# A change to a kernel

A Trainium2 kernel in raw Bass for eight cores. Each change is traced through the code before it is run; then its result is given, and at the end why.

## The inputs

From the reference program:

~~~python
kernel_name = 'mk_decoder_preln_d1_seqx_r8_e34ec3'
~~~

The reference program's inputs, by name, type and shape, before any split over the cores:

~~~text
x: float32 [16, 128, 256]
ctx_512: float32 [16, 128, 64]
L0_attn_W_qkv: float32 [256, 3072]
L0_attn_W_out: float32 [2048, 256]
L0_attn_s: float32 [1, 8, 4]
L0_xattn_Wq: float32 [2048, 256]
L0_xattn_w_kc_q: float32 [16, 128, 192]
L0_xattn_w_kc_kv: float32 [16, 128, 64]
L0_xattn_W_qr: float32 [16, 192, 64]
L0_xattn_W_kr: float32 [16, 64, 64]
L0_xattn_Wo: float32 [256, 2048]
L0_ffn_router_w: float32 [8, 256]
L0_ffn_norm_w: float32 [256]
L0_ffn_gate_w: float32 [8, 256, 128]
L0_ffn_up_w: float32 [8, 256, 128]
L0_ffn_down_w: float32 [8, 128, 256]
~~~

## The kernel

This version passes the check below. Parts that the changes do not touch are left out, as marked.

~~~python
import numpy as np
import concourse.bass as bass
from concourse import mybir
from contextlib import ExitStack
F32 = mybir.dt.float32
F32R = mybir.dt.float32r
I32 = mybir.dt.int32
ALU = mybir.AluOpType
ACT = mybir.ActivationFunctionType
AX = mybir.AxisListType
NCORES = 8
BATCHES = 16
NB = BATCHES // NCORES
P = 128
D = 256
DC = D // P
HD = 64
# ... lines 18 to 20 left out
SU, CU = 4, 2
SELF = NB * SU
UNITS = SELF + NB * CU
NSTAGE = 6
# ... lines 25 to 64 stand in the diff
def decoder_layer(nc, x, ctx, wqkv, wout, sink, wqr_t, wkr_t, wkcq_t, wq, wkckv, wo_t, router, norm_w,
                  experts, ident, mask, rope, rope_c, tri, out):
    with ExitStack() as stack:
        def sb(name, shape, dt=F32):
            return stack.enter_context(nc.sbuf_tensor(name, shape, dt))
        def sem(name):
            return stack.enter_context(nc.semaphore(name))
        def bank(name):
            return stack.enter_context(nc.psum_tensor(name, [P, 512], F32))
        def over(name, shape, dt, host, skip):
# ... lines 75 to 81 stand in the diff
        wout_sb = [sb(f"wout_{x}", [P, 16, D], F32R) for x in ("hi", "lo")]
        wqr_sb = sb("wqr_sb", [96, 2, 16, HD])
# ... lines 84 to 93 left out
        mask_sb = sb("mask_sb", [P, P])
# ... lines 95 to 100 stand in the diff
        router_f = sb("router_f", [P, DC, 8])
        router_w = [sb(f"router_w_{x}", [P, DC, 8], F32R) for x in ("hi", "lo")]
        tri_sb = sb("tri_sb", [P, 8, 8])
        X = sb("X", [P, NB, D])
# ... lines 105 to 111 stand in the diff
        ln_rs = [sb(f"ln_rs{part}", [P, NB, 2]) for part in range(3)]
        ln_also = [sb(f"ln_also{part}", [P, NB]) for part in range(3)]
# ... lines 114 to 128 stand in the diff
        table_keeper = sb("table_keeper", [P, 1])
        neg_peak, row_sum, inv_sum = [sb(name, [P, 4, 8]) for name in ("neg_peak", "row_sum", "inv_sum")]
        probs_t = [sb(f"probs_t{j}", [P, 512]) for j in range(2)]
        head_out = [[sb(f"head_out{i}_{x}", [P, 4, P], F32R) for x in ("hi", "lo")] for i in range(2)]
# ... lines 133 to 147 left out
        y_ps = bank("y_ps")
        ld_x, ld_const, ld_ident, ld_ctx = sem("ld_x"), sem("ld_const"), sem("ld_ident"), sem("ld_ctx")
        ld_rope = sem("ld_rope")
        ld_stage = [sem(f"ld_stage{i}") for i in range(NSTAGE)]
        ld_wkcq = [sem(f"ld_wkcq{v}") for v in range(2)]
        ld_wq = [sem(f"ld_wq{half}") for half in range(2)]
# ... lines 154 to 165 stand in the diff
        inv_ready, normed, last_normed = [sem(x) for x in ("inv_ready", "normed", "last_normed")]
        p_turned, p_t0_ready, p_t1_ready = sem("p_turned"), sem("p_t0_ready"), sem("p_t1_ready")
        pv_done, o_hi, o_ready, o_used = sem("pv_done"), sem("o_hi"), sem("o_ready"), sem("o_used")
        g_done, g_out, b_done, b_out = sem("fold_g_done"), sem("fold_g_out"), sem("fold_b_done"), sem("fold_b_out")
# ... lines 170 to 177 left out
        gate_tanh, silu_ready, gates_weighed = sem("gate_tanh"), sem("silu_ready"), sem("gates_weighed")
        hidden_first, hidden_ready = sem("hidden_first"), sem("hidden_ready")
        h_turned, h_t_hi, h_t_ready = sem("h_turned"), sem("h_t_hi"), sem("h_t_ready")
        down_done, y_added = sem("down_done"), sem("y_added")
# ... lines 182 to 196 stand in the diff
        def proj_bank(*item):
            return proj_ps[BANKS.index(item) % 2]
        def wait_turn_bank(pe, *item):
            i = TURNS.index(item) - 2
            if i < 0:
                return
# ... lines 203 to 212 stand in the diff
                pe.wait_ge(p_t1_ready, which + 1)
            elif kind == "kv":
                pe.wait_ge(kv_ready, which + 1)
            else:
                pe.wait_ge(h_t_ready, which + 1)
        def wait_proj_bank(pe, *item):
            i = BANKS.index(item) - 2
# ... lines 220 to 229 stand in the diff
                pe.wait_ge(free, which + 1)
        def hidden_there(i):
            return (hidden_first, i + 1) if i < 2 else (hidden_ready, i - 1)
        def gate_bank(i):
            return proj_bank("gate", i) if i % 2 == 0 else score_ps[0]
        def up_bank(i):
# ... lines 236 to 247 stand in the diff
            return n == 0 or last_of_batch(n - 1)
        def scaled_here(part, b):
            return part == 1 and b == 0
# ... lines 251 to 258 left out
        def nothing():
            pass
        block = stack.enter_context(nc.Block())
# ... lines 262 to 279 stand in the diff
            load_chunk(2, wqkv[:, 2])
            for k in range(3, NPROJ):
# ... lines 282 to 286 left out
            sp.dma_start(ctx_sb[:], ctx.rearrange("b l d -> l b d")).then_inc(ld_ctx, 16)
            sp.dma_start(rope_c_sb[:], rope_c).then_inc(ld_ctx, 16)
            for dst, src in ((router_sb, router), (norm_sb, norm_w), (tri_sb, tri)):
# ... lines 290 to 302 stand in the diff
            sp.dma_start(wkckv_sb[:], wkckv).then_inc(ld_wkckv, 16)
# ... lines 304 to 310 left out
        def _(pe):
            def turn(dst, src):
                return nc.tensor.transpose(dst, src, ident_sb[:])
            def accumulate(ps, pairs, start, stop, left_lo, between=nothing, right_lo=None):
                for i, (left, right) in enumerate(pairs):
                    nc.tensor.matmul(ps, left[0], right[0], start=start and i == 0, stop=False)
                    if right_lo is None:
                        nc.tensor.matmul(ps, left[0], right[1], start=False, stop=False)
                if right_lo is not None:
                    pe.wait_ge(*right_lo)
                    for left, right in pairs:
                        nc.tensor.matmul(ps, left[0], right[1], start=False, stop=False)
                between()
                pe.wait_ge(*left_lo)
                for i, (left, right) in enumerate(pairs):
                    last = nc.tensor.matmul(ps, left[1], right[0], start=False, stop=stop and i == len(pairs) - 1)
                return last
            def turn_norm(k):
                pe.wait_ge(xn_ready, k + 1)
                if k < 2 * NB:
                    wait_turn_bank(pe, "ln", k)
                else:
                    pe.wait_ge(x_added, k - NB + 1)
                ps = norm_bank(k)
# ... lines 335 to 373 stand in the diff
                if n:
# ... lines 375 to 501 left out
            def logits(b):
                pe.wait_ge(xn_t_ready, 2 * NB + b + 1)
                pe.wait_ge(rw_ready, 4)
                accumulate(y_ps[:, 0:8],
                           [([t[:, c, :] for t in xn_t[b]], [w[:, c, :] for w in router_w]) for c in range(DC)],
                           True, True, (xn_t_ready, 2 * NB + b + 1)).then_inc(logit_done, 1)
            def experts_gate(b, half):
                i, cols = 2 * b + half, slice(half * 512, (half + 1) * 512)
# ... lines 510 to 516 stand in the diff
                else:
# ... lines 518 to 541 left out
            def experts_out(b, half, between=nothing):
# ... lines 543 to 548 left out
                accumulate((pv_ps, y_ps)[b][:, 0:D],
# ... lines 550 to 589 stand in the diff
                    turn_norm(2)
                if n == 9:
                    weigh_values(7)
                if n in (6, 8, 9):
# ... lines 594 to 601 stand in the diff
                    project_out(n - 3)
# ... lines 603 to 643 left out
        def _(dve):
# ... lines 645 to 673 left out
            def also(part, seqs):
                nc.vector.tensor_scalar(ln_also[part][:, seqs], ln_rs[part][:, seqs, 0], ALSO_TIMES[part], None,
                                        ALU.mult).then_inc(scale_ready, 1)
            def first_norms():
# ... lines 678 to 683 left out
                for b in range(NB):
# ... lines 685 to 691 stand in the diff
                dve.wait_ge(o_used, (SU * (i + 1)) if i < NB else SELF + CU * (i - NB + 1))
                nc.vector.tensor_tensor(X[:, b, :], y_ps[:, 0:D], X[:, b, :], ALU.add).then_inc(x_added, 1)
# ... lines 694 to 719 left out
            def steps_of(chain, count):
# ... lines 721 to 757 stand in the diff
                    dve.wait_ge(p_turned, 2 * (n - 3))
                b = batch_of(n)
# ... lines 760 to 766 stand in the diff
                    for i in range(4):
                        h = 4 * half + i
# ... lines 769 to 775 stand in the diff
# ... lines 776 to 780 left out
            def inverse_sums(n, half=0):
                buf, heads = n % 4, heads_in(n, half)
# ... lines 783 to 798 left out
            def take_heads(n):
                dve.wait_ge(o_hi, n + 1)
                hi, lo = head_out[n % 2]
                low_half(flat(lo), pv_ps[:], flat(hi)).then_inc(o_ready, 1)
            def fold_b_out(v):
# ... lines 804 to 811 stand in the diff
                nc.vector.tensor_copy(fold_a[:, :, 2 * t:2 * t + 2, :],
                                      proj_bank("a", t)[:].rearrange("p (c i k) -> p c i k", c=DC, i=2))\
                    .then_inc(a_out, 1)
            def fold_n_out(t):
                dve.wait_ge(n_hi, t + 1)
                hi, lo = [flat(w)[:, t * 512:(t + 1) * 512] for w in fold_n]
# ... lines 818 to 827 left out
            def router(b):
# ... lines 829 to 841 left out
                own = r_log[:, :, None].to_broadcast([P, 8, 8])
                nc.vector.tensor_tensor(r_gt[:], other, own, ALU.is_gt)
                yield from step(nc.vector.tensor_tensor(r_eq[:], other, own, ALU.is_equal))
# ... lines 845 to 851 stand in the diff
# ... lines 852 to 883 left out
            def take_hidden(b, half):
                dve.wait_ge(h_t_hi, 2 * b + half + 1)
                hi, lo = hidden_t[half]
# ... lines 887 to 891 left out
# ... lines 892 to 910 stand in the diff
                if n and n != 7:
# ... lines 912 to 925 stand in the diff
# ... lines 926 to 964 left out
        def _(act):
# ... lines 966 to 1007 stand in the diff
                nc.scalar.activation(k_t[b][:, 0, :], turn_bank("kv", b)[:, 0:P], ACT.Copy).then_inc(kv_ready, 1)
# ... lines 1009 to 1059 left out
            def router_exp(b):
                act.wait_ge(r_arg_ready, b + 1)
# ... lines 1062 to 1068 stand in the diff
                                     scale=ln_also[2][:, b:b + 1]).then_inc(gate_tanh, 1)
# ... lines 1070 to 1082 left out
            def take_hidden(b, half):
# ... lines 1084 to 1086 left out
                    act.wait_ge(down_done, i - 1)
# ... lines 1088 to 1113 stand in the diff
                    if n >= 2 and n not in (3, 7, 9):
                        take_weights(n - 2)
                    if n == 9:
                        take_heads(7)
                        fold_n_out(2)
                    if n == 7:
                        take_latent_queries(1)
# ... lines 1121 to 1130 stand in the diff
                    take_weights(n - 2, both=True)
                if n == 7:
# ... lines 1133 to 1140 stand in the diff
                    fold_a_out(2)
# ... lines 1142 to 1177 left out
        def _(pool):
            def normalise(n):
                for half in range(halves_of(n)):
                    pool.wait_ge(inv_ready, parts_done(n, half))
                    heads = heads_in(n, half)
                    if n == UNITS - 1 and half == 1:
                        heads = slice(4, 6)
                    count = heads.stop - heads.start
# ... lines 1186 to 1201 stand in the diff
                nc.gpsimd.tensor_tensor(lo, landing(k)[0], hi.bitcast(F32), ALU.subtract)\
                    .then_inc(split_lo(k)[0], 1)
# ... lines 1204 to 1211 left out
            def rotate_latents():
# ... lines 1213 to 1220 left out
                for side in range(2):
                    nc.gpsimd.tensor_tensor(latents[:, :, side, 0:half], ctx_cos[:, :, 0:half], ctx_sb[:, :, half:HD],
                                            ALU.add)
# ... lines 1224 to 1240 stand in the diff
                    rotate_latents()
# ... lines 1242 to 1250 left out
    rope = np.stack([np.stack([cos, cos], 1), np.stack([-sin, sin], 1)], 1)
# ... lines 1252 to 1265 left out
    wqkv = banks.reshape(DC, P, NPROJ, 512).transpose(1, 2, 0, 3).reshape(P, NPROJ, 1024)
    wout = L0_attn_W_out.reshape(4, 2, 4, HD, D).transpose(0, 2, 1, 3, 4).reshape(2048, D)
    sink = L0_attn_s.reshape(4, 2, 4).transpose(0, 2, 1).reshape(32)
    rope, rope_c = _rope_tables()
# ... lines 1270 to 1295 left out
    split = {"x", "ctx"}
# ... lines 1297 to 1307 left out
~~~

## The check

Each version is built for the chip and then run in the instruction-level simulator with its race detector on. The run must end, and the outputs must be finite and agree with the reference within bounds. A version can fail by a data race, a semaphore race, a deadlock, NaN or inf, wrong values, a read of memory that it has not written, or a refusal by the build. The simulator fills memory that was never written with NaN and refuses most reads of bytes that still belong to an earlier tile.

## Change 1, to the kernel above

~~~diff
--- before.py
+++ after.py
@@ -25,40 +25,28 @@
 ROOT_MAGIC = 0x5f3759df
 ALSO_TIMES = [HD ** -0.5, -1.0, 0.5]
 RSTEPS = 8
-WARM = (0, 0)
-PROJ = ["k", "q0", "q1", "q2", "q3", "v"]
+PROJ = ["k", "q0", "v", "q1", "q2", "q3"]
 ROPED = ["k", "q0", "q1", "q2", "q3"]
-NPROJ, NROPE = len(PROJ), len(ROPED)
-ROPE_BUF = {"k": 0, "q0": 1, "q1": 2, "q2": 0, "q3": 2}
-ROPE_BEFORE = {"k": 3 - NROPE, "q0": 1 - NROPE, "q1": 4 - NROPE, "q2": 0, "q3": 2}
+NPROJ = len(PROJ)
+FIRST_PIECES = [("k", 0), ("k", 1), ("q0", 0), ("q0", 1), ("v", 0)]
+UNIT_PIECES = {0: [("q1", 0), ("q1", 1), ("v", 1)], 1: [("q2", 0), ("q2", 1)], 2: [("q3", 0), ("q3", 1)]}
+PIECES = FIRST_PIECES + [piece for u in range(3) for piece in UNIT_PIECES[u]]
+PARTNER = [row ^ 1 for row in range(32)]
 SPLIT_OUT, SPLIT_FFN, NSPLIT = 6, 10, 16
 EXPERT_ORDER = [4, 5, 0, 1, 2, 3]
 OUT_STEP = {1: 0, 2: 1, 3: 2, 4: 3}
 EXPERT_STEP = {5: [0], 6: [1], 7: [2], 8: [3], 10: [4, 5]}
-def self_inputs(n):
-    b, u = divmod(n, SU)
-    own = lambda *what: [(b, w) for w in what]
-    next_ = lambda *what: [(b + 1, w) for w in what if b + 1 < NB]
-    if n >= SELF:
-        return [], [], []
-    return [(own("q2", "q3") if b == 0 else own("q2"), own("q2"), own("q1")),
-            (own("v") if b == 0 else own("q3", "v"), own("q3"), own("q2")),
-            (next_("k", "q0"), next_("k", "q0"), own("q3")),
-            (next_("q1"), next_("q1"), next_("k", "q0"))][u]
-TURNS = [("ln", 0), ("k", 0), ("q0", 0)]
-BANKS = [("proj", 0, s) for s in range(3)]
+TURNS = [("ln", 0), ("ln", 1), ("rope", 0), ("rs", 0)]
+BANKS = [("proj", *piece) for piece in FIRST_PIECES]
 MID = {3: [("b", 0)], 5: [("at", 1)], 6: [("a", 1)], 7: [("a", 3)], 8: [("n", 0)], 9: [("n", 2)]}
 EARLY = {5: [("a", 0)], 6: [("at", 3)]}
 LATE = {1: [("g", 0)], 2: [("g", 1)], 3: [("b", 1)], 4: [("at", 0)], 5: [("at", 2)], 6: [("a", 2)],
         7: [("cq", 0), ("cq", 1)], 8: [("n", 1)]}
 for _n in range(10):
-    _made, _, _turned = self_inputs(_n)
-    _qk = [(_w, _b) for _b, _w in _turned] + ([("ln", 1)] if _n == 1 else [])
-    _weights = [("p0", _n - 2), ("p1", _n - 2)] if _n >= 2 else []
-    TURNS += _weights + _qk if _n == 3 else _qk + _weights
+    TURNS += [("p0", _n - 2), ("p1", _n - 2)] if _n >= 2 else []
     TURNS += {5: [("kv", 0)], 7: [("ln", 2)], 8: [("kv", 1)]}.get(_n, [])
-    _banks = [("proj", _b, PROJ.index(_w)) for _b, _w in _made]
-    BANKS += _banks[:1] + MID.get(_n, []) + EARLY.get(_n, []) + _banks[1:] + LATE.get(_n, [])
+    BANKS += [("proj", *_piece) for _piece in UNIT_PIECES.get(_n, [])]
+    BANKS += MID.get(_n, []) + EARLY.get(_n, []) + LATE.get(_n, [])
 TURNS += [("p0", 8), ("p1", 8), ("ln", 3), ("p0", 9), ("p1", 9), ("p0", 10), ("p1", 10), ("p0", 11), ("p1", 11),
           ("h", 0), ("h", 1), ("h", 2), ("h", 3)]
 BANKS += [("n", 3), ("cq", 3), ("gate", 0), ("up", 0), ("gate", 2), ("up", 2)]
@@ -75,7 +63,7 @@
             return nc.alloc_sbuf_tensor_at(name, shape, dt, offset=nc.lookup_mloc(host).addr + skip)
         stage = [sb(f"stage{i}", [P, 1024]) for i in range(NSTAGE)]
         big_w = [sb(f"big_w_{x}", [P, 6144], F32R) for x in ("hi", "lo")]
-        wqkv_sb = [w[:].rearrange("p (s c n) -> p s c n", s=NPROJ, c=DC) for w in big_w]
+        q_both = over("q_both", [P, SU, NB, 4, P], F32, "big_w_hi", 0)
         gate_sb = [w[:, 0:2048].rearrange("p (c n) -> p c n", c=DC) for w in big_w]
         up_sb = [w[:, 2048:4096].rearrange("p (c n) -> p c n", c=DC) for w in big_w]
         down_sb = [w[:, 4096:6144].rearrange("p (e n) -> p e n", e=8) for w in big_w]
@@ -95,6 +83,8 @@
         no_mask = sb("no_mask", [P, P])
         sink_sb = sb("sink_sb", [P, 32])
         rope_sb = sb("rope_sb", [P, 2, 2, 16])
+        rope_w = sb("rope_w", [P, 2, 2, 32, 2])
+        rope_t = sb("rope_t", [P, 2, P])
         rope_c_sb = sb("rope_c_sb", [P, 2, HD])
         router_sb = sb("router_sb", [P, DC, 8])
         norm_sb = sb("norm_sb", [P, DC])
@@ -105,7 +95,7 @@
         xn_both = sb("xn", [P, 2, D])
         xn = [xn_both[:, i, :] for i in range(2)]
         xn_t = [[sb(f"xn_t{i}_{x}", [P, DC, P], F32R) for x in ("hi", "lo")] for i in range(2)]
-        xn_whole = sb("xn_whole", [P, DC, P])
+        xn_whole = sb("xn_whole", [P, DC, NB, P])
         xn_tf = [over(f"xn_tf{i}", [P, DC, P], F32, f"xn_t{i}_hi", 0) for i in range(2)]
         ln_st = sb("ln_st", [P, 6, 6])
         ln_mv = sb("ln_mv", [P, 6, 2])
@@ -114,15 +104,17 @@
         ln_square = sb("ln_square", [P, NB])
         ln_both = sb("ln_both", [P, NB])
         root = [sb(f"root_{x}", [P, NB]) for x in ("var", "half", "guess", "fix")]
-        q_t = [sb(f"q_t{i}", [P, 4, P]) for i in range(2)]
-        k_t = [sb(f"k_t{i}", [P, SU, P]) for i in range(2)]
+        k_both = sb("k_both", [P, NB, SU, P])
+        k_t = [k_both[:, b] for b in range(NB)]
+        latent_q = [sb(f"latent_q{i}", [P, 4, P]) for i in range(2)]
+        scaled_rope = sb("scaled_rope", [P, 2, NB, P])
+        partner = [sb(f"partner{i}", [P, 2, NB, P]) for i in range(2)]
+        rs_wide = partner[0][:, 0]
         v_n = [sb(f"v_n{i}", [P, 8, HD]) for i in range(2)]
         ctx_sb = sb("ctx_sb", [P, NB, HD])
         ctx_cos = sb("ctx_cos", [P, NB, HD])
         latents = sb("latents", [P, NB, 2, HD])
-        roped = [sb(f"roped{i}", [P, 8, 4, 16]) for i in range(3)]
-        fold_b = [over("fold_b0", [P, 512], F32, "xn", 0), over("fold_b1", [P, 512], F32, "roped1", 0)]
-        rot = [sb(f"rot{i}", [P, 2, 8, 2, 16]) for i in range(2)]
+        fold_b = [over("fold_b0", [P, 512], F32, "xn", 0), sb("fold_b1", [P, 512])]
         rows = [sb(f"probs{i}", [P, 8, P + 2]) for i in range(4)]
         probs = [r[:, :, 0:P] for r in rows]
         gate_keeper = sb("gate_keeper", [P, 8])
@@ -154,12 +146,15 @@
         ld_wqr, ld_wkr, ld_wo, ld_wkckv = [sem(f"ld_{x}") for x in ("wqr", "wkr", "wo", "wkckv")]
         ld_ffn = sem("ld_ffn")
         stored = sem("stored")
-        w_hi, qkv_lo, wout_lo, expert_lo = [sem(f"w_{x}") for x in ("hi", "qkv_lo", "wout_lo", "expert_lo")]
+        w_hi, wout_lo, expert_lo = [sem(f"w_{x}") for x in ("hi", "wout_lo", "expert_lo")]
         x_added, stats, norm_step, scale_ready = [sem(x) for x in ("x_added", "stats", "norm_step", "scale_ready")]
         xn_ready, ln_turned, xn_t_hi, xn_t_ready = sem("xn_ready"), sem("ln_turned"), sem("xn_t_hi"), sem("xn_t_ready")
         projected, v_out = sem("projected"), sem("v_out")
-        plain_out, rot_done, roped_done, qk_turned = sem("plain_out"), sem("rot_done"), sem("roped_done"), sem("qk_turned")
-        k_ready, q_ready = sem("k_ready"), sem("q_ready")
+        rope_plain, rope_laid, rope_turned, rope_turned_out = [
+            sem(x) for x in ("rope_plain", "rope_laid", "rope_turned", "rope_turned_out")]
+        rs_ready, rs_turned, rope_scaled = sem("rs_ready"), sem("rs_turned"), sem("rope_scaled")
+        swapped, cos_done = sem("swapped"), sem("cos_done")
+        sin_done, roped = [[sem(f"{x}{b}") for b in range(NB)] for x in ("sin_done", "roped")]
         zeroed = sem("zeroed")
         sink_ready = sem("sink_ready")
         scored, peaked, exped = sem("scored"), sem("peaked"), sem("exped")
@@ -182,15 +177,13 @@
         def flat(t):
             return t[:].rearrange("p a b -> p (a b)")
         def landing(k):
-            return stage[k % NSTAGE][:], (ld_stage[k % NSTAGE], 16 * (k // NSTAGE + 1))
+            return stage[k % NSTAGE][:], (ld_stage[k % NSTAGE], 16 * (k // NSTAGE + 1 + (k % NSTAGE == 0)))
         def split_place(k):
             if SPLIT_OUT <= k < SPLIT_FFN:
                 return [flat(w)[:, (k - SPLIT_OUT) * 1024:(k - SPLIT_OUT + 1) * 1024] for w in wout_sb]
             k = k if k < SPLIT_OUT else EXPERT_ORDER[k - SPLIT_FFN]
             return [w[:, k * 1024:(k + 1) * 1024] for w in big_w]
         def split_lo(k):
-            if k < SPLIT_OUT:
-                return qkv_lo, k + 1
             return (wout_lo, k - SPLIT_OUT + 1) if k < SPLIT_FFN else (expert_lo, k - SPLIT_FFN + 1)
         def turn_bank(*item):
             return turn_ps[TURNS.index(item) % 2]
@@ -203,10 +196,10 @@
             kind, which = TURNS[i]
             if kind == "ln":
                 pe.wait_ge(xn_t_ready, which + 1)
-            elif kind == "k":
-                pe.wait_ge(k_ready, which + 1)
-            elif kind[0] == "q":
-                pe.wait_ge(q_ready, SU * which + int(kind[1]) + 1)
+            elif kind == "rope":
+                pe.wait_ge(rope_turned_out, 1)
+            elif kind == "rs":
+                pe.wait_ge(rope_scaled, 1)
             elif kind == "p0":
                 pe.wait_ge(p_t0_ready, which + 1)
             elif kind == "p1":
@@ -220,10 +213,11 @@
             if i < 0:
                 return
             kind, which = BANKS[i][0], BANKS[i][-1]
-            if kind == "proj" and PROJ[which] == "v":
-                pe.wait_ge(v_out, BANKS[i][1] + 1)
+            if kind == "proj" and BANKS[i][1] == "v":
+                pe.wait_ge(v_out, which + 1)
             elif kind == "proj":
-                pe.wait_ge(rot_done, NROPE * BANKS[i][1] + which + 1)
+                pe.wait_ge(swapped, roped_piece(BANKS[i][1], which) + 1)
+                pe.wait_ge(cos_done, roped_piece(BANKS[i][1], which) + 1)
             else:
                 free = {"g": g_out, "b": b_out, "at": at_out, "a": a_out, "n": n_out, "cq": cq_ready,
                         "gate": silu_ready, "up": up_read}[kind]
@@ -236,12 +230,17 @@
             return proj_bank("up", i) if i % 2 == 0 else score_ps[1]
         def latent_query_bank(i):
             return score_ps[0] if i == CU else proj_bank("cq", i)
-        def proj_scale(b, what):
-            return ln_also[0][:, b:b + 1] if what[0] == "q" else ln_rs[0][:, b, 0:1]
+        def roped_piece(what, half):
+            return 2 * ROPED.index(what) + half
+        def piece_number(what, which):
+            return PIECES.index((what, which)) + 1
+        def roped_into(what, half):
+            into = k_both if what == "k" else q_both[:, int(what[1])]
+            return into[:, :, 2 * half:2 * half + 2, :].rearrange("p b m t -> p m b t")
         def norm_bank(k):
             return turn_bank("ln", k)[:, 0:D] if k < 2 * NB else y_ps[:, D:2 * D]
         def queries_of(n):
-            return q_t[n % 2]
+            return q_both[:, n % SU, n // SU] if n < SELF else latent_q[n % 2]
         def last_of_batch(n):
             return n in (SU - 1, SELF - 1, SELF + CU - 1, UNITS - 1)
         def first_of_batch(n):
@@ -262,18 +261,20 @@
         @block.sync
         def _(sp):
             def load_chunk(k, src):
-                if k >= NSTAGE:
+                if NSTAGE <= k < NSTAGE + NPROJ:
+                    sp.wait_ge(projected, piece_number(PROJ[k - NSTAGE], 1))
+                elif k >= NSTAGE:
                     sp.wait_ge(*split_lo(k - NSTAGE))
-                    if k - NSTAGE < NPROJ:
-                        sp.wait_ge(projected, k - NSTAGE + 1)
                 place, (loaded, _) = landing(k)
                 sp.dma_start(place, src).then_inc(loaded, 16)
             def load_expert(i):
                 load_chunk(SPLIT_FFN + i, experts[:, EXPERT_ORDER[i]])
             sp.dma_start(X[:], x.rearrange("b s d -> s b d")).then_inc(ld_x, 16)
+            sp.dma_start(rope_sb[:], rope).then_inc(ld_rope, 16)
             sp.dma_start(ident_sb[:], ident).then_inc(ld_ident, 16)
-            load_chunk(0, wqkv[:, 0])
-            sp.dma_start(rope_sb[:], rope).then_inc(ld_rope, 16)
+            halves = [w.rearrange("p (c h n) -> p h c n", c=DC, h=2) for w in (landing(0)[0], wqkv[:, 0])]
+            for half in range(2):
+                sp.dma_start(halves[0][:, half], halves[1][:, half]).then_inc(ld_stage[0], 16)
             load_chunk(1, wqkv[:, 1])
             sp.dma_start(mask_sb[:], mask).then_inc(ld_const, 16)
             sp.dma_start(sink_sb[:], sink.partition_broadcast(P)).then_inc(ld_const, 16)
@@ -290,13 +291,11 @@
                 sp.dma_start(dst[:], src).then_inc(ld_ffn, 16)
             for k in range(3):
                 load_chunk(SPLIT_OUT + k, wout[:, k])
-            sp.wait_ge(projected, NPROJ + PROJ.index("q0") + 1)
             sp.dma_start(wq_sb[:, 0:8], wq[:, 0:8]).then_inc(ld_wq[0], 16)
             load_chunk(SPLIT_OUT + 3, wout[:, 3])
             sp.wait_ge(g_done, 2)
             sp.dma_start(wo_sb[:], wo_t).then_inc(ld_wo, 16)
             load_expert(0)
-            sp.wait_ge(projected, NPROJ + PROJ.index("q2") + 1)
             sp.dma_start(wq_sb[:, 8:16], wq[:, 8:16]).then_inc(ld_wq[1], 16)
             load_expert(1)
             sp.wait_ge(b_done, 2)
@@ -335,39 +334,53 @@
                 for c in range(DC):
                     last = turn(ps[:, c * P:(c + 1) * P], xn[k % 2][:, c * P:(c + 1) * P])
                 last.then_inc(ln_turned, 1)
-            def project(b, what):
+            def turn_rope():
+                pe.wait_ge(rope_laid, 2)
+                wait_turn_bank(pe, "rope", 0)
+                for x in range(2):
+                    last = turn(turn_bank("rope", 0)[:, x * P:(x + 1) * P],
+                                rope_w[:, x].rearrange("p j e a -> p (j e a)"))
+                last.then_inc(rope_turned, 1)
+            def turn_scales():
+                pe.wait_ge(rs_ready, 1)
+                wait_turn_bank(pe, "rs", 0)
+                for b in range(NB):
+                    last = turn(turn_bank("rs", 0)[:, b * P:(b + 1) * P], rs_wide[:, b, :])
+                last.then_inc(rs_turned, 1)
+            def project(what, half, between=nothing):
                 seq = PROJ.index(what)
-                wait_proj_bank(pe, "proj", b, seq)
-                if b == 0:
-                    pe.wait_ge(xn_t_ready, 1)
-                    place, loaded = landing(seq)
-                    pe.wait_ge(*loaded)
-                    chunk = place.rearrange("p (c n) -> p c n", c=DC)
+                wait_proj_bank(pe, "proj", what, half)
+                place, (loaded, count) = landing(seq)
+                pe.wait_ge(loaded, 16 if seq == 0 and half == 0 else count)
+                chunk = place.rearrange("p (c h m j a e) -> p c h m j e a", c=DC, h=2, m=2, j=2, a=2)
+                for m in range(2):
                     for c in range(DC):
-                        last = nc.tensor.matmul(proj_bank("proj", b, seq)[:], xn_whole[:, c, :], chunk[:, c, :],
+                        last = nc.tensor.matmul(proj_bank("proj", what, half)[:, m * NB * P:(m + 1) * NB * P],
+                                                chunk[:, c, half, m],
+                                                xn_whole[:, c].rearrange("p b t -> p (b t)"),
                                                 start=c == 0, stop=c == DC - 1)
-                    last.then_inc(projected, 1)
-                    return
-                if seq == 0:
-                    pe.wait_ge(xn_t_hi, b)
-                pe.wait_ge(w_hi, seq + 1)
-                accumulate(proj_bank("proj", b, seq)[:],
-                           [([t[:, c, :] for t in xn_t[b]], [w[:, seq, c, :] for w in wqkv_sb]) for c in range(DC)],
-                           True, True, (xn_t_ready, b + 1), right_lo=split_lo(seq)).then_inc(projected, 1)
-            def turn_qk(b, what):
-                pe.wait_ge(roped_done, b * NROPE + ROPED.index(what) + 1)
-                wait_turn_bank(pe, what, b)
-                ps = turn_bank(what, b)
-                src = roped[ROPE_BUF[what]][:].rearrange("p a b c -> p (a b c)")
-                for m in range(4):
-                    last = turn(ps[:, m * P:(m + 1) * P], src[:, m * P:(m + 1) * P])
-                last.then_inc(qk_turned, 1)
+                    if m == 0:
+                        between()
+                last.then_inc(projected, 1)
+            def project_values(b):
+                seq = PROJ.index("v")
+                wait_proj_bank(pe, "proj", "v", b)
+                place, loaded = landing(seq)
+                pe.wait_ge(*loaded)
+                chunk = place.rearrange("p (c n) -> p c n", c=DC)
+                for c in range(DC):
+                    last = nc.tensor.matmul(proj_bank("proj", "v", b)[:], xn_whole[:, c, b, :], chunk[:, c, :],
+                                            start=c == 0, stop=c == DC - 1)
+                last.then_inc(projected, 1)
+            def make(what, which):
+                if what == "v":
+                    project_values(which)
+                else:
+                    project(what, which)
             def scores(n):
                 b, u = batch_of(n), n % SU if n < SELF else 0
                 if n < SELF:
-                    pe.wait_ge(q_ready, n + 1)
-                    if u == 0:
-                        pe.wait_ge(k_ready, b + 1)
+                    pe.wait_ge(roped[b], roped_piece(f"q{u}", 1) + 1)
                 else:
                     pe.wait_ge(cq_ready, n - SELF + 1)
                     pe.wait_ge(kv_ready, b + 1)
@@ -510,7 +523,7 @@
                 if i == 0:
                     pe.wait_ge(expert_lo, 4)
                 if half == 0:
-                    pe.wait_ge(xn_t_hi, NB + b)
+                    pe.wait_ge(xn_t_hi, b + 1)
                     wait_proj_bank(pe, "gate", i)
                 elif b == 0:
                     pe.wait_ge(peaked, 2 * UNITS)
@@ -550,40 +563,28 @@
                            [([t[:, e, :] for t in hidden_t[half]], [w[:, 4 * half + e, :] for w in down_sb])
                             for e in range(4)],
                            half == 0, half == 1, (h_t_ready, 2 * b + half + 1), between).then_inc(down_done, 1)
-            def keep_busy(count):
-                for _ in range(count):
-                    nc.tensor.matmul(y_ps[:, 0:P], no_mask[:], no_mask[:], start=True, stop=True)
-            pe.wait_ge(zeroed, 1)
-            keep_busy(WARM[0])
             pe.wait_ge(ld_ident, 16)
-            turn_norm(0)
-            keep_busy(WARM[1])
-            project(0, "k")
-            project(0, "q0")
-            turn_qk(0, "k")
-            project(0, "q1")
-            turn_qk(0, "q0")
+            for b in range(NB):
+                turn_norm(b)
+            turn_rope()
+            pe.wait_ge(xn_t_ready, NB)
+            for what, which in FIRST_PIECES:
+                if (what, which) == ("k", 0):
+                    project(what, which, turn_scales)
+                else:
+                    make(what, which)
             for n in range(10):
-                made, _, turned = self_inputs(n)
                 scores(n)
                 if n == 8:
                     project_out(4)
-                for b, what in turned if n != 3 else ():
-                    turn_qk(b, what)
-                if n == 1:
-                    turn_norm(1)
                 if n >= 3:
                     weigh_values(n - 3)
-                for b, what in made[:1] if n != 3 else ():
-                    project(b, what)
+                for what, which in UNIT_PIECES.get(n, []):
+                    make(what, which)
                 if n >= 2:
                     turn_weights(n - 2, MID.get(n, ()) if n < 9 else ())
                 if n == 9:
                     fold_outputs(2)
-                for b, what in turned if n == 3 else ():
-                    turn_qk(b, what)
-                for b, what in made if n == 3 else ():
-                    project(b, what)
                 for piece, i in EARLY.get(n, ()):
                     fill[piece](i)
                 if n == 7:
@@ -594,8 +595,6 @@
                     project_out(n - 3)
                 if n == 8:
                     turn_latents(1)
-                for b, what in made[1:]:
-                    project(b, what)
                 for piece, i in LATE.get(n, ()):
                     fill[piece](i)
                 if n in (3, 4, 5):
@@ -685,7 +684,7 @@
                     center_tokens(b, b)
                 yield from then(nc.vector.tensor_scalar(root[0][:], ln_mv[:, 0:NB, 1], LN_EPS, None, ALU.add))
                 yield from inverse_root(ln_rs[0][:, :, 0], NB)
-                also(0, slice(0, NB))
+                nc.vector.tensor_copy(rs_wide, ln_rs[0][:, :, 0:1].to_broadcast([P, NB, P])).then_inc(rs_ready, 1)
             def residual_and_norm(i):
                 b, part = i % NB, 1 + i // NB
                 k = NB + i
@@ -721,37 +720,40 @@
                 return [lambda: next(chain, None)] * count
             def low_half(dst, whole, hi):
                 return nc.vector.tensor_tensor(dst, whole, hi.bitcast(F32), ALU.subtract)
-            def split(k):
-                dve.wait_ge(w_hi, k + 1)
-                hi, lo = split_place(k)
-                low_half(lo, landing(k)[0], hi).then_inc(split_lo(k)[0], 1)
             def take_tokens(k, hi_too=False):
                 hi, lo = xn_t[k % 2]
                 if hi_too:
                     dve.wait_ge(ln_turned, k + 1)
                     nc.vector.tensor_copy(flat(hi), norm_bank(k)).then_inc(xn_t_hi, 1)
-                dve.wait_ge(xn_t_hi, k if k < NB else k - NB)
+                dve.wait_ge(xn_t_hi, k - 2 * NB + 1)
                 low_half(flat(lo), norm_bank(k), flat(hi)).then_inc(xn_t_ready, 1)
-            def rotate(b, what):
-                r, seq = ROPED.index(what), PROJ.index(what)
-                i = b * NROPE + r
-                src = proj_bank("proj", b, seq)[:].rearrange("p (h t a d) -> p h t a d", t=2, a=2, d=16)[:, :, :, 0, :]
-                dve.wait_ge(plain_out, i + 1)
+            def scale_rope():
+                dve.wait_ge(rope_turned_out, 1)
+                dve.wait_ge(rs_turned, 1)
+                scales = turn_bank("rs", 0)[:, 0:NB * P].rearrange("p (b t) -> p b t", b=NB)
+                nc.vector.tensor_tensor(scaled_rope[:], scales[:, None].to_broadcast([P, 2, NB, P]),
+                                        rope_t[:, :, None].to_broadcast([P, 2, NB, P]), ALU.mult)\
+                    .then_inc(rope_scaled, 1)
+            def rope_piece(what, half):
+                i = roped_piece(what, half)
+                bank = proj_bank("proj", what, half)[:].rearrange("p (m b t) -> p m b t", m=2, b=NB)
+                swap, into = partner[i % 2], roped_into(what, half)
+                dve.wait_ge(projected, piece_number(what, half))
+                if i == 0:
+                    dve.wait_ge(rope_scaled, 1)
                 if i >= 2:
-                    dve.wait_ge(roped_done, i - 1)
-                for x in range(2):
-                    last = nc.vector.scalar_tensor_tensor(
-                        out=rot[i % 2][:, x], in0=src, scalar=proj_scale(b, what),
-                        in1=rope_sb[:, x][:, None].to_broadcast([P, 8, 2, 16]), op0=ALU.mult, op1=ALU.mult)
-                last.then_inc(rot_done, 1)
-            def add_rotated(b, what):
-                i = b * NROPE + ROPED.index(what)
-                dve.wait_ge(rot_done, i + 1)
-                dst = roped[ROPE_BUF[what]][:].rearrange("p h (t a) d -> p h t a d", a=2)[:, :, :, 0, :]
-                for t in range(2):
-                    last = nc.vector.tensor_tensor(dst[:, :, t, :], rot[i % 2][:, 0, :, t, :],
-                                                   rot[i % 2][:, 1, :, 1 - t, :], ALU.add)
-                last.then_inc(roped_done, 1)
+                    for b in range(NB):
+                        dve.wait_ge(roped[b], i - 1)
+                nc.vector.stream_shuffle(swap[:], bank, PARTNER).then_inc(swapped, 1)
+                nc.vector.tensor_tensor(into, bank, scaled_rope[:, 0][:, None].to_broadcast([P, 2, NB, P]), ALU.mult)\
+                    .then_inc(cos_done, 1)
+                dve.wait_ge(swapped, i + 1)
+                nc.vector.tensor_tensor(swap[:, :, 0], swap[:, :, 0],
+                                        scaled_rope[:, 1, 0][:, None].to_broadcast([P, 2, P]), ALU.mult)\
+                    .then_inc(sin_done[0], 1)
+                dve.wait_ge(cos_done, i + 1)
+                dve.wait_ge(sin_done[0], i + 1)
+                nc.vector.tensor_tensor(into[:, :, 0], into[:, :, 0], swap[:, :, 0], ALU.add).then_inc(roped[0], 1)
             def peaks(n, others=(), middle=()):
                 buf, u, masked = n % 4, n % SU, n < SELF
                 if n >= 4:
@@ -760,7 +762,7 @@
                 if masked:
                     dve.wait_ge(sink_ready, SU)
                 elif not scaled_here(1, b):
-                    dve.wait_ge(scale_ready, b + 2)
+                    dve.wait_ge(scale_ready, b + 1)
                 for half in range(2):
                     dve.wait_ge(scored, 2 * n + half + 1)
                     nc.vector.memset(gate_keeper[:, 2 * buf + half:2 * buf + half + 1], 0.0)
@@ -769,7 +771,7 @@
                         last = nc.vector.tensor_tensor_reduce(
                             out=rows[buf][:, h, 1:P + 1], in0=score_ps[half][:, i * P:(i + 1) * P],
                             in1=(mask_sb if masked else no_mask)[:],
-                            scale=-1.0 if masked or scaled_here(1, b) else ln_also[1][:, b:b + 1],
+                            scale=-HD ** -0.5 if masked else -1.0 if scaled_here(1, b) else ln_also[1][:, b:b + 1],
                             scalar=rows[buf][:, h, P + 1:P + 2] if masked else -MASKED,
                             op0=ALU.add, op1=ALU.min, accum_out=neg_peak[:, buf, h:h + 1])
                         if i == 3:
@@ -804,8 +806,6 @@
                 dve.wait_ge(b_done, v + 1)
                 if v == 0:
                     dve.wait_ge(ln_turned, NB)
-                else:
-                    dve.wait_ge(qk_turned, NROPE + ROPED.index("q0") + 1)
                 nc.vector.tensor_copy(fold_b[v][:], proj_bank("b", v)[:]).then_inc(b_out, 1)
             def fold_a_out(t):
                 dve.wait_ge(a_done, t + 1)
@@ -845,7 +845,7 @@
                 yield from step(nc.vector.tensor_tensor(r_eq[:], r_eq[:], tri_sb[:], ALU.mult))
                 yield from step(nc.vector.tensor_tensor(r_gt[:], r_gt[:], r_eq[:], ALU.add))
                 yield from step(nc.vector.reduce_sum(r_rank[:], r_gt[:], AX.X))
-                dve.wait_ge(scale_ready, NB + b + 2)
+                dve.wait_ge(scale_ready, NB + b + 1)
                 nc.vector.tensor_scalar(r_arg[:], r_log[:], r_max[:], ln_both[:, b:b + 1], ALU.subtract, ALU.mult)\
                     .then_inc(r_arg_ready, 1)
                 yield
@@ -892,19 +892,13 @@
             dve.wait_ge(zeroed, 1)
             dve.wait_ge(ld_x, 16)
             weave(first_norms())
-            dve.wait_ge(ld_rope, 16)
-            split(0)
-            rotate(0, "k")
-            add_rotated(0, "k")
-            rotate(0, "q0")
-            add_rotated(0, "q0")
-            split(1)
-            rotate(0, "q1")
-            split(2)
+            scale_rope()
+            for what, half in FIRST_PIECES:
+                if what != "v":
+                    rope_piece(what, half)
             dve.wait_ge(ld_const, 16 * 2)
             fold_out = {"b": fold_b_out, "a": fold_a_out, "n": fold_n_out}
             for n in range(10):
-                _, rotated, _ = self_inputs(n)
                 peaks(n, middle=[lambda: take_heads(6)] if n == 9 else ())
                 if n >= 4 and n not in (7, 9):
                     take_heads(n - 3)
@@ -912,14 +906,11 @@
                     inverse_sums(n - 1)
                 if n == 3:
                     take_heads(0)
-                if n == 1:
-                    take_tokens(1)
+                for what, half in UNIT_PIECES.get(n, []):
+                    if what != "v":
+                        rope_piece(what, half)
                 if n >= 2 and n not in (3, 7, 9):
                     take_weights(n - 2)
-                for b, what in rotated:
-                    rotate(b, what)
-                if n < 3:
-                    split(3 + n)
                 if n == 3:
                     router_weights()
                 if n == 9:
@@ -966,42 +957,23 @@
             def split(k):
                 place, loaded = landing(k)
                 act.wait_ge(*loaded)
-                if k >= SPLIT_FFN:
-                    act.wait_ge(projected, NB * NPROJ)
+                if k >= SPLIT_FFN and EXPERT_ORDER[k - SPLIT_FFN] < SU:
+                    act.wait_ge(scored, 2 * (SU + EXPERT_ORDER[k - SPLIT_FFN] + 1))
                 nc.scalar.activation(split_place(k)[0], place, ACT.Copy).then_inc(w_hi, 1)
             def take_tokens(k):
                 act.wait_ge(ln_turned, k + 1)
-                if k == 0 or NB <= k < 2 * NB:
-                    nc.scalar.activation(flat(xn_tf[k % 2] if k else xn_whole), norm_bank(k), ACT.Copy)\
+                if k < 2 * NB:
+                    nc.scalar.activation(xn_tf[k % 2][:] if k >= NB else xn_whole[:, :, k, :],
+                                         norm_bank(k).rearrange("p (c t) -> p c t", c=DC), ACT.Copy)\
                         .then_inc(xn_t_ready, 1)
                 else:
                     nc.scalar.activation(flat(xn_t[k % 2][0]), norm_bank(k), ACT.Copy)\
                         .then_inc(xn_t_hi, 1)
-            def take_plain(b, what):
-                seq = PROJ.index(what)
-                act.wait_ge(projected, b * NPROJ + seq + 1)
-                act.wait_ge(scale_ready, 1)
-                ps = proj_bank("proj", b, seq)
-                scale = proj_scale(b, what)
-                if what == "v":
-                    nc.scalar.activation(v_n[b][:].rearrange("p a b -> p (a b)"), ps[:], ACT.Copy, scale=scale)\
-                        .then_inc(v_out, 1)
-                    return
-                if b * NROPE + ROPE_BEFORE[what] >= 0:
-                    act.wait_ge(qk_turned, b * NROPE + ROPE_BEFORE[what] + 1)
-                dst = roped[ROPE_BUF[what]][:].rearrange("p h (t a) d -> p h t a d", a=2)[:, :, :, 1, :]
-                src = ps[:].rearrange("p (h t a d) -> p h t a d", t=2, a=2, d=16)[:, :, :, 1, :]
-                nc.scalar.activation(dst, src, ACT.Copy, scale=scale).then_inc(plain_out, 1)
-            def take_qk(b, what):
-                act.wait_ge(qk_turned, b * NROPE + ROPED.index(what) + 1)
-                ps = turn_bank(what, b)
-                if what == "k":
-                    nc.scalar.activation(flat(k_t[b]), ps[:], ACT.Copy).then_inc(k_ready, 1)
-                else:
-                    n = b * SU + int(what[1])
-                    if n >= 2:
-                        act.wait_ge(scored, 2 * n - 2)
-                    nc.scalar.activation(flat(q_t[n % 2]), ps[:], ACT.Copy).then_inc(q_ready, 1)
+            def take_values(b):
+                act.wait_ge(projected, piece_number("v", b))
+                act.wait_ge(rs_ready, 1)
+                nc.scalar.activation(v_n[b][:].rearrange("p a b -> p (a b)"), proj_bank("proj", "v", b)[:], ACT.Copy,
+                                     scale=ln_rs[0][:, b, 0:1]).then_inc(v_out, 1)
             def take_latents(b):
                 act.wait_ge(kv_turned, b + 1)
                 act.wait_ge(scored, 2 * SU * (b + 1))
@@ -1062,7 +1034,7 @@
                 nc.scalar.activation(r_exp[:], r_arg[:], ACT.Exp).then_inc(r_exped, 1)
             def gate_tanhs(b, half):
                 act.wait_ge(gate_done, 2 * b + half + 1)
-                act.wait_ge(scale_ready, NB + b + 2)
+                act.wait_ge(scale_ready, NB + b + 1)
                 if b:
                     act.wait_ge(silu_ready, 2 * b + half - 1)
                 nc.scalar.activation(gate_t[half], gate_bank(2 * b + half)[:], ACT.Tanh,
@@ -1088,26 +1060,16 @@
                 nc.scalar.activation(flat(hidden_t[half][0]), turn_bank("h", i)[:], ACT.Copy).then_inc(h_t_hi, 1)
             act.wait_ge(zeroed, 1)
             nc.scalar.activation(table_keeper[:], no_mask[:, 0:1], ACT.Exp)
-            take_tokens(0)
-            split(0)
-            take_plain(0, "k")
-            split(1)
-            take_plain(0, "q0")
-            take_qk(0, "k")
-            split(2)
-            take_plain(0, "q1")
-            take_qk(0, "q0")
-            split(3)
+            for k in range(NB):
+                take_tokens(k)
+            act.wait_ge(rope_turned, 1)
+            nc.scalar.activation(flat(rope_t), turn_bank("rope", 0)[:, 0:2 * P], ACT.Copy).then_inc(rope_turned_out, 1)
+            take_values(0)
             fold_out = {"g": fold_g_out, "at": fold_at_out, "n": fold_n_out}
             for n in range(10):
-                made, _, turned = self_inputs(n)
                 def between():
-                    for b, what in turned if n == 3 else ():
-                        take_qk(b, what)
-                    for b, what in made[:1]:
-                        take_plain(b, what)
-                    if n in (0, 1):
-                        split(4 + n)
+                    if n == 0:
+                        take_values(1)
                     for piece, i in MID.get(n, ()):
                         if piece == "at":
                             fold_at_out(i)
@@ -1121,10 +1083,6 @@
                     for piece, i in EARLY.get(n, ()):
                         if piece == "at":
                             fold_at_out(i)
-                for b, what in turned if n != 3 else ():
-                    take_qk(b, what)
-                if n == 1:
-                    take_tokens(1)
                 if n >= 3:
                     take_heads(n - 3)
                 if n in (3, 7, 9):
@@ -1133,8 +1091,6 @@
                     take_tokens(2)
                     take_latent_queries(0)
                 exponentials(n, between)
-                for b, what in made[1:]:
-                    take_plain(b, what)
                 if n in (5, 8):
                     take_latents(n // 8)
                 if n == 6:
@@ -1186,16 +1142,18 @@
                     nc.gpsimd.tensor_tensor(probs[n % 4][:, heads, :], probs[n % 4][:, heads, :],
                                             inv_sum[:, n % 4, heads][:, :, None].to_broadcast([P, count, P]), ALU.mult)\
                         .then_inc(normed, 1)
-            def add_rotated(b, what):
-                i = b * NROPE + ROPED.index(what)
-                pool.wait_ge(rot_done, i + 1)
-                dst = roped[ROPE_BUF[what]][:].rearrange("p h (t a) d -> p h t a d", a=2)[:, :, :, 0, :]
-                for t in range(2):
-                    last = nc.gpsimd.tensor_tensor(dst[:, :, t, :], rot[i % 2][:, 0, :, t, :],
-                                                   rot[i % 2][:, 1, :, 1 - t, :], ALU.add)
-                last.then_inc(roped_done, 1)
+            def rope_piece(what, half):
+                i = roped_piece(what, half)
+                swap, into = partner[i % 2], roped_into(what, half)
+                pool.wait_ge(swapped, i + 1)
+                nc.gpsimd.tensor_tensor(swap[:, :, 1], swap[:, :, 1],
+                                        scaled_rope[:, 1, 1][:, None].to_broadcast([P, 2, P]), ALU.mult)\
+                    .then_inc(sin_done[1], 1)
+                pool.wait_ge(cos_done, i + 1)
+                pool.wait_ge(sin_done[1], i + 1)
+                nc.gpsimd.tensor_tensor(into[:, :, 1], into[:, :, 1], swap[:, :, 1], ALU.add).then_inc(roped[1], 1)
             def split(k):
-                pool.wait_ge(w_hi, k + 1)
+                pool.wait_ge(w_hi, k - SPLIT_OUT + 1)
                 if k >= SPLIT_FFN and EXPERT_ORDER[k - SPLIT_FFN] < 4:
                     pool.wait_ge(at_done, 4)
                 hi, lo = split_place(k)
@@ -1224,17 +1182,26 @@
                     last = nc.gpsimd.tensor_tensor(latents[:, :, side, half:HD], ctx_cos[:, :, half:HD],
                                                    ctx_sb[:, :, 0:half], ALU.add)
                 last.then_inc(kv_copied, 1)
+            for x in range(2):
+                nc.gpsimd.memset(rope_w[:, x], 1.0 - x).then_inc(rope_plain, 1)
             nc.gpsimd.memset(no_mask[:], 0.0).then_inc(zeroed, 1)
+            pool.wait_ge(rope_plain, 2)
+            pool.wait_ge(ld_rope, 16)
+            for a in range(2):
+                nc.gpsimd.tensor_copy(rope_w[:, :, :, 0:16, a],
+                                      rope_sb[:, :, 1 - a][:, :, None].to_broadcast([P, 2, 2, 16])).then_inc(rope_laid, 1)
             pool.wait_ge(ld_const, 16 * 2)
             for u in range(SU):
                 place_sinks(u)
-            pool.wait_ge(roped_done, 2)
-            add_rotated(0, "q1")
+            for what, half in FIRST_PIECES:
+                if what != "v":
+                    rope_piece(what, half)
             for n in range(12):
                 if n:
                     normalise(n - 1)
-                for b, what in self_inputs(n)[1]:
-                    add_rotated(b, what)
+                for what, half in UNIT_PIECES.get(n, []):
+                    if what != "v":
+                        rope_piece(what, half)
                 if n in OUT_STEP:
                     split(SPLIT_OUT + OUT_STEP[n])
                 if n == 4:
~~~

### Trace

1. Hunks in order.
- Constants: `PROJ` becomes k,q0,v,q1,q2,q3. `FIRST_PIECES`, `UNIT_PIECES`, `PIECES` and `PARTNER` are new; `TURNS` and `BANKS` are rebuilt.
- Buffers: `q_both` over `big_w_hi`; new `rope_w`, `rope_t`, `k_both`, `latent_q`, `scaled_rope`, `partner`; `rs_wide` aliases `partner[0]`; `xn_whole` grows; `fold_b1` gets its own space; `roped` (buffers) and `rot` go.
- Semaphores: the rope set is replaced and `qkv_lo` goes.
- `landing` adds one to stage 0's count; bank waits change.
- SP: chunk 0 arrives in two DMAs on `ld_stage[0]`; chunk reuse waits on `projected`.
- PE: `turn_rope`, `turn_scales`, transposed `project`, `project_values`.
- DVE: `scale_rope`, `rope_piece`; `scale_ready` counts drop by one; the mask scale is -HD**-0.5.
- ACT: tokens of both batches, `take_values`, an expert split wait on `scored`.
- Pool: rope layout, `rope_piece`, `w_hi` offset.

2. Layout. 512 columns = h2·m2·j2·a2·e32. `chunk[:, c, half, m]` is [P,2,32,2], so output partition = 64j+2e+a. The partner of a is p^1, inside each group of 32. The moving operand is 2·128=256 columns, and two m groups fill 512 fp32, one bank. Group m=0 has stopped before m=1 starts, so clearing its bits loses nothing. Whether the builder takes this three-dimensional stationary operand the Trainium skill does not say.

3. Rope values. The old result was out[t]=src[t]·cos + src[1-t]·rope[1,1-t]. `rope_w[:, :, :, 0:16, a]` takes `rope_sb[:, :, 1 - a]`, so a=0 uses +sin on the partner and a=1 uses -sin. Entries e≥16 hold 1 and 0 from the memsets, which precede `pool.wait_ge(rope_plain, 2)`. The same map holds. Queries and keys share the permutation, so their dot product is unchanged.

4. Query scale. The factor rs now sits in `scaled_rope`, and HD^-0.5 moved to `scale=-HD ** -0.5 if masked`, which Python reads as -0.125. Values agree for masked units. `also(0, ...)` is gone, and the printed waits b+2 and NB+b+2 each drop by one.

5. Is `rs_wide` overwritten too early? Its writer increments `rs_ready`; PE reads it after `pe.wait_ge(rs_ready, 1)`. DVE waits `rs_turned` in `scale_rope` before shuffle 0 writes `partner[0]`. Ordered.

6. Turn banks: ln0→0, ln1→1, rope→0, rs→1, p0,0→0, p1,0→1. The rope turn waits `xn_t_ready` 1 and rs waits 2. p0,0 waits `rope_turned_out` 1 and p1,0 waits `rope_scaled` 1. Each read ends before the next write.

7. Projection banks: k0,k1,q00,q01,v0,q10,q11,v1,q20,q21,g0,q30,q31,g1. q00 waits `swapped` 1 and `cos_done` 1; v0 waits 3 and 3; q11 waits `v_out` 1; q21 waits `v_out` 2; q31 waits `g_out` 1. `PIECES` order matches PE order, so `projected` values 1..12 match. Piece 0 on DVE needs `rs_turned`, which PE issues between k0's two groups: no cycle. The place where ACT empties g0 is left out, so q31's wait cannot be fully traced.

8. `rope_piece` trips. i=0: shuffle →`swapped` 1, cosine →`cos_done` 1, sine waits `swapped` 1, add waits both. i=2 reuses `partner[0]` after both `roped[b]` reach 1. i=9 waits both at 8, meaning piece 7, the previous user of `partner[1]`. Pool touches only index 1 of the batch dimension; DVE's sine and add touch index 0. Pool's add of batch 1 waits DVE's `cos_done`. Each operation has at most one PSUM input, and Pool has none. `scores(n)` waits `roped[b]` for q's half 1, at least 4, which also covers k.

9. Is `q_both` overwritten by expert weights? `q_both` takes 4·4096=16384 B of `big_w_hi`'s 24576. Expert chunk e<4 covers unit e's 4096 B; ACT waits `scored` ≥2(4+e+1), that is, batch 1 unit e finished. Chunks 4 and 5 lie above. Covered.

10. Token counts. `xn_t_ready` is 1,2 for `xn_whole`, 3,4 for `xn_tf`, 5,6 from DVE. `xn_t_hi` now begins at k=4 with 1, and both `k - 2 * NB + 1` and `b + 1` agree. `w_hi` is 1 for chunk 6, as `k - SPLIT_OUT + 1` gives.

11. Space. Removed: roped 6144, rot 4096. Added: partner 4096, scaled_rope 2048, fold_b1 2048, rope_w, rope_t and xn_whole growth 1024 each, 11264 in all. Growth is 1024 B, and the total cannot be formed.

12. Chunk 0's load. `for half in range(2)` issues two DMAs, each `.then_inc(ld_stage[0], 16)`, with no wait between them. Stage 0 counts are 32 for k=0, 48 for k=6, 64 for k=12, as `landing` gives. But PE runs `pe.wait_ge(loaded, 16 if seq == 0 and half == 0 else count)`: for k0 it waits for 16 while 32 are coming.

13. Does 16 mean the first half landed? The Trainium skill's page on DMA bandwidth and descriptors says a DMA's engines finish independently, completion is not FIFO per issuing engine, and with two DMAs in flight on one semaphore the later one's increments can fill the earlier one's count. For example, 10 from the first and 6 from the second make 16 while part of half 0 is missing. PE would then multiply bytes still in flight. Both DMAs are on SP, which gives no completion order. Nothing else PE waits on covers them: `xn_t_ready` follows `ld_x` and `ld_ident`, and `rope_laid` follows `ld_rope`.

14. Do other loads share a partial count? `ld_const` is waited at 32, its printed full total. `ld_wq` has one semaphore per half. Later users of `ld_stage[0]` load only after `projected` 2, by which time PE has waited for 32. The partial wait at 16 is the only one seen.

15. The host code ordering `wqkv` by `PROJ` is left out and stays open.

16. Weighing. Apart from q31's wait (step 7), bank, rope and overlay bookkeeping close on printed lines. The wait for 16 on `ld_stage[0]` can be met by increments of either unordered DMA. The program states this on every schedule, and it occurs at the first projection, before any output. A semaphore race report is forecast; the same access could also be named a data race on `stage0`.

Verdict before the run: it fails with a semaphore race (chance of passing: 20 in 100).

### Result

The version was refused by the build.

~~~text
AssertionError: matmul: the stationary operand (lhsT) lowers to [[1024, 128], [64, 2], [1, 32], [32, 2]], which must be a [K, M] pattern with exactly one free dimension (got 4 dims including the partition dim); slice or rearrange lhsT so its free dims merge (the compiler back end: "RHS AP can only have one free dimension")
  line 1272, in kernel: decoder_layer(nc, **args)
  line 309, in decoder_layer: @block.tensor
  line 573, in _: project(what, which, turn_scales)
  line 358, in project: last = nc.tensor.matmul(proj_bank("proj", what, half)[:, m * NB * P:(m + 1) * NB * P],
~~~

## Trying a fix

The message refuses the stationary operand of `project`: after the partition entry [1024, 128] come [64, 2], [1, 32], [32, 2], three free dimensions where one is allowed. They are j, e and a of `chunk[:, c, half, m]`; the change's rearrange to `m j e a` puts a, step 32, inside e, step 1, so nothing merges. A repair has to keep output partition 64j+2e+a, because `PARTNER` swaps p with p^1 inside 32 rows. Plain contiguous columns would put the partner 32 rows away. The host line that builds `wqkv` can interleave the roped banks and leave v in its order; each slice is then 128 contiguous columns. Trace steps 12 and 13 also found the wait for 16 on `ld_stage[0]` shared by two DMAs; the first half gets its own semaphore.

~~~diff
--- before.py
+++ after.py
@@ -140,5 +140,5 @@
         y_ps = bank("y_ps")
         ld_x, ld_const, ld_ident, ld_ctx = sem("ld_x"), sem("ld_const"), sem("ld_ident"), sem("ld_ctx")
-        ld_rope = sem("ld_rope")
+        ld_rope, ld_first = sem("ld_rope"), sem("ld_first")
         ld_stage = [sem(f"ld_stage{i}") for i in range(NSTAGE)]
         ld_wkcq = [sem(f"ld_wkcq{v}") for v in range(2)]
@@ -178,5 +178,5 @@
             return t[:].rearrange("p a b -> p (a b)")
         def landing(k):
-            return stage[k % NSTAGE][:], (ld_stage[k % NSTAGE], 16 * (k // NSTAGE + 1 + (k % NSTAGE == 0)))
+            return stage[k % NSTAGE][:], (ld_stage[k % NSTAGE], 16 * (k // NSTAGE + 1))
         def split_place(k):
             if SPLIT_OUT <= k < SPLIT_FFN:
@@ -275,5 +275,5 @@
             halves = [w.rearrange("p (c h n) -> p h c n", c=DC, h=2) for w in (landing(0)[0], wqkv[:, 0])]
             for half in range(2):
-                sp.dma_start(halves[0][:, half], halves[1][:, half]).then_inc(ld_stage[0], 16)
+                sp.dma_start(halves[0][:, half], halves[1][:, half]).then_inc((ld_first, ld_stage[0])[half], 16)
             load_chunk(1, wqkv[:, 1])
             sp.dma_start(mask_sb[:], mask).then_inc(ld_const, 16)
@@ -352,6 +352,6 @@
                 wait_proj_bank(pe, "proj", what, half)
                 place, (loaded, count) = landing(seq)
-                pe.wait_ge(loaded, 16 if seq == 0 and half == 0 else count)
-                chunk = place.rearrange("p (c h m j a e) -> p c h m j e a", c=DC, h=2, m=2, j=2, a=2)
+                pe.wait_ge(*((ld_first, 16) if seq == 0 and half == 0 else (loaded, count)))
+                chunk = place.rearrange("p (c h m n) -> p c h m n", c=DC, h=2, m=2)
                 for m in range(2):
                     for c in range(DC):
@@ -1231,5 +1231,8 @@
     wk, wv = L0_attn_W_qkv[:, 2048:2560], L0_attn_W_qkv[:, 2560:3072]
     banks = np.stack([{"k": wk, "v": wv}.get(s) if s in "kv" else wq[:, int(s[1])] for s in PROJ], 1)
-    wqkv = banks.reshape(DC, P, NPROJ, 512).transpose(1, 2, 0, 3).reshape(P, NPROJ, 1024)
+    banks = banks.reshape(DC, P, NPROJ, 512)
+    paired = banks.reshape(DC, P, NPROJ, 8, 2, 32).swapaxes(4, 5).reshape(DC, P, NPROJ, 512)
+    banks = np.where(np.array([what in ROPED for what in PROJ])[:, None], paired, banks)
+    wqkv = banks.transpose(1, 2, 0, 3).reshape(P, NPROJ, 1024)
     wout = L0_attn_W_out.reshape(4, 2, 4, HD, D).transpose(0, 2, 1, 3, 4).reshape(2048, D)
     sink = L0_attn_s.reshape(4, 2, 4).transpose(0, 2, 1).reshape(32)
~~~

Each stationary slice becomes one run of 128 columns, and host column 64j+2e+a carries the old column 64j+32a+e, so the rope values keep their places. Half 0 of chunk 0 waits for 16 on `ld_first`, half 1 for 16 on `ld_stage[0]`; chunks 6 and 12 count 32 and 48. Open risks are the left-out host lines that order `banks`, the SBUF total, and a later refusal or race that this build error hid. Chance of passing: 72 in 100.

The patched version passed the check.

The patched version passed the check; it was not run on a chip. The patch cures the fault: the column order is now made on the host and each stationary slice is one run. The interleaving that `project` did with a view leaves the kernel for the layout of `wqkv`. The two halves of chunk 0 still load separately. No run tested the `ld_first` hunks alone, so they are not proven.

## Why change 1 failed

Outside DoubleRow, the build takes a stationary operand only if its free dimensions merge into one: for steps and counts like those here, each outer step must equal the next inner step times its count. The kernel before the change met this with `xn_whole[:, c, :]`, a single run, as stationary operand; the weights were the moving one. A second rule, on which the refusal does not turn, is the DMA page's: with two DMAs in flight on one semaphore, only their full sum shows that a given one of them has landed.

On a chip. The build refuses this version, so no program exists and nothing reaches a chip.

The trace in hindsight. Step 2 went wrong. It wrote that the slice is "[P,2,32,2]", left open whether the builder takes it, and went on. It never worked out the steps 64, 1, 32, which show from the rearrange string alone that nothing merges. Step 16 dropped the open point, although a build refusal precedes any race report. The diff also swapped the operand roles: the permuted weights became stationary, where the earlier code moved them.

Steps 12 and 13 named a second fault: a wait for 16 on `ld_stage[0]` while two DMAs add 32. That reading fits the DMA page, but no run shows it, because the build stopped first. The patched version does not have it: half 0 counts on `ld_first`, half 1 on `ld_stage[0]`, and `landing` loses its extra 16.

The order of `banks`, open in step 15, shows in the patch's context as `for s in PROJ`. The space total, open in step 11, did not stop the patched version from passing.

To carry over. When a change makes a view with several free dimensions the stationary operand of a matmul, write out its step and count per free dimension and check that they merge into one. Treat an unresolved operand form as a possible build refusal, ranked ahead of races.
